# A change to a kernel

A Trainium2 kernel in raw Bass. Each change is traced through the code before it is run; then its result is given, and at the end why.

## The inputs

From the reference program:

~~~python
kernel_name = 'mk_decoder_postln_d1_seqx_r8_88a288'
~~~

The reference program's inputs, by name, type and shape:

~~~text
x: float32 [32, 64, 128]
ctx_1024: float32 [32, 64, 128]
mask_BxS2_fk1: float32 [32, 64]
L0_attn_W_aiv: float32 [128, 3072]
L0_attn_decay_bias: float32 [1024]
L0_attn_W_mix: float32 [1024, 128]
L0_attn_b_mix: float32 [128]
L0_xattn_Wp: float32 [128, 128]
L0_xattn_bp: float32 [128]
L0_ffn_routing_W: float32 [8, 128]
L0_ffn_expert_bias: float32 [8]
L0_ffn_sW1: float32 [128, 64]
L0_ffn_sb1: float32 [64]
L0_ffn_sW2: float32 [64, 128]
L0_ffn_sb2: float32 [128]
L0_ffn_rW1: float32 [8, 128, 64]
L0_ffn_rb1: float32 [8, 64]
L0_ffn_rW2: float32 [8, 64, 128]
L0_ffn_rb2: float32 [8, 128]
~~~

## The kernel

This version passes the check below. Parts that the changes do not touch are left out, as marked.

~~~python
import concourse.bass as bass
from concourse import mybir
from contextlib import ExitStack
def decoder_layer(nc, x, ctx_in, mask, w_aiv, decay_bias, w_mix, b_mix, wp, bp, routing_w,
                  expert_bias, s_w1, s_b1, s_w2, s_b2, r_w1, r_b1, r_w2, r_b2, out):
    F32, BF16, U32 = mybir.dt.float32, mybir.dt.bfloat16, mybir.dt.uint32
    ALU, ACT, AXX = mybir.AluOpType, mybir.ActivationFunctionType, mybir.AxisListType.X
    B, S, D = x.shape
    P = 128
    SEQ_T = P // S
    TILES = B * S // P
    TG = 4
    GROUPS = TILES // TG
    TOK = TG * P
    SEQ_G = TG * SEQ_T
    REC = w_mix.shape[0]
    CT = REC // P
    PAD = S + 1
    LEN = SEQ_G * PAD
    NH = 16
    DK = D // NH
    HH = NH // 2
    PAIRS = HH // 2
    UNITS = 2 * TG
    VC = DK + 1
    E, HID = r_b1.shape
    MT = E * HID // P
# ... lines 28 to 30 left out
    with ExitStack() as stack:
        def sb(name, shape, dt=F32):
            return stack.enter_context(nc.sbuf_tensor(name, shape, dt))
        def sem(name):
            return stack.enter_context(nc.semaphore(name))
        x_nat = sb("x_nat", [P, TILES, D])
        ctx_nat = sb("ctx_nat", [P, TILES, D])
        ctx_key = sb("ctx_key", [P, B, D])
# ... lines 39 to 47 left out
        NV = CT + MT + 1 + TILES
# ... lines 49 to 52 left out
        mask_key = sb("mask_key", [P, B])
# ... lines 54 to 56 left out
        bias_bc = sb("bias_bc", [P, 2 * D + E])
        ones_row = sb("ones_row", [1, P])
        ident = sb("ident", [P, P])
        kmask = sb("kmask", [P, HH])
        sel = sb("sel", [E + 1, MT, P])
        ind = sb("ind", [SEQ_T, P], BF16)
        iota_i = sb("iota_i", [P, TG * E], mybir.dt.int32)
        iota_f = sb("iota_f", [P, TG, E])
        restart = sb("restart", [P, LEN])
        xT = sb("xT", [P, TILES * P])
        cT = sb("cT", [P, TILES, P])
        a_buf = sb("a_buf", [P, CT, LEN])
        q_buf = sb("q_buf", [P, CT, LEN])
# ... lines 70 to 81 stand in the diff
        rden = sb("rden", [P, 2, NH])
        rdenm = sb("rdenm", [P, 2, NH])
# ... lines 84 to 90 stand in the diff
        top_i = sb("top_i", [P, TG, 8], U32)
        top_f = sb("top_f", [P, TG, 8])
        rt = [sb(f"rt{n}", [P, TG, E]) for n in range(12)]
        cf = sb("cf", [P, TG, E + 1])
        cfT = sb("cfT", [E + 1, TOK])
# ... lines 96 to 102 stand in the diff
        ZA, ZI, ZV, SC, TR, PV, CB, MX = bank
        x_in = [sem(f"x_in{g}") for g in range(GROUPS)]
        ctx_in_s = [sem(f"ctx_in{g}") for g in range(GROUPS)]
        key_in = sem("key_in")
        waiv_in = [sem(f"waiv_in{n}") for n in range(4)]
        small_in = sem("small_in")
        w_in = sem("w_in")
        out_done = sem("out_done")
# ... lines 111 to 115 left out
        prep_copied = sem("prep_copied")
        xb_made = sem("xb_made")
        za_ready, zi_ready, zv_ready = sem("za_ready"), sem("zi_ready"), sem("zv_ready")
        a_made, i_made, a2_made, s_made = sem("a_made"), sem("i_made"), sem("a2_made"), sem("s_made")
        a_clamped, iv_made, g_made = sem("a_clamped"), sem("iv_made"), sem("g_made")
        sig_made, u_made, h_made = sem("sig_made"), sem("u_made"), sem("h_made")
# ... lines 122 to 128 left out
        x1T_ready, x1T_made = sem("x1T_ready"), sem("x1T_made")
        kexp_made, v2_made = sem("kexp_made"), sem("v2_made")
        score_ready, max_made, shifted = sem("score_ready"), sem("max_made"), sem("shifted")
        exp_made, pT_ready, pT_made, pv_ready = sem("exp_made"), sem("pT_ready"), sem("pT_made"), sem("pv_ready")
# ... lines 133 to 135 left out
        x2T_ready, x2T_made = sem("x2T_ready"), sem("x2T_made")
        lg_ready, lg_made = sem("lg_ready"), sem("lg_made")
        top_made, topi_made, topf_made = sem("top_made"), sem("topi_made"), sem("topf_made")
        nabs_made, expl_made, ln1p_made = sem("nabs_made"), sem("expl_made"), sem("ln1p_made")
        route_step = sem("route_step")
        sp_made, act_made, cf_made = sem("sp_made"), sem("act_made"), sem("cf_made")
        cfT_ready, cfT_made = sem("cfT_ready"), sem("cfT_made")
# ... lines 143 to 148 left out
        PREP = ["vec", "mask", "x0", "wp", "rw", "bias"] + [f"x{g}" for g in range(1, GROUPS)] + \
               [f"c{g}" for g in range(GROUPS)]
        prep_at = lambda name: PREP.index(name) + 1
        prep_bank = lambda n: (SC, MX, TR, PV)[n % 4]
        PREP_BIAS, PREP_ALL = prep_at("bias"), len(PREP)
        PREP_X = [prep_at(f"x{g}") for g in range(GROUPS)]
        EARLY = prep_at("x0")
        SMALL = 12
# ... lines 157 to 163 stand in the diff
        tile = lambda ap, t: ap[:, t * P:(t + 1) * P]
        def head_start(engine, *sems):
            for s in sems:
                engine.sem_inc(s, 1)
        def groups(body, engine):
            body(0, None, None)
            body(1, 0, None)
            with engine.Fori(2, GROUPS) as i:
                body(i, i - 1, i - 2)
            body(None, GROUPS - 1, GROUPS - 2)
            body(None, None, GROUPS - 1)
        first = lambda g: isinstance(g, int) and g == 0
        block = stack.enter_context(nc.Block())
        @block.sync
        def _(sp):
            sp.sem_inc(out_done, 16)
# ... lines 180 to 207 left out
        def _(pool):
# ... lines 209 to 217 left out
            for half in range(2):
# ... lines 219 to 222 left out
                step(nc.gpsimd.affine_select(out=km, in_=km, compare_op=ALU.is_ge, fill=0.0, base=DK - 1,
                                             pattern=[[DK, HH]], channel_multiplier=-1))
            step(nc.gpsimd.memset(sel[:, :, :], 0.0))
            nc.gpsimd.affine_select(out=sel[:, :, :].rearrange("e m (b h) -> e m b h", b=2),
                                    in_=sel[:, :, :].rearrange("e m (b h) -> e m b h", b=2),
                                    compare_op=ALU.not_equal, fill=1.0, base=0,
                                    pattern=[[-2, MT], [-1, 2], [0, HID]], channel_multiplier=1).then_inc(const_made, 1)
            step(nc.gpsimd.memset(ind[:, :], 0.0))
            nc.gpsimd.affine_select(out=ind[:, :].rearrange("b (c q) -> b c q", c=SEQ_T),
                                    in_=ind[:, :].rearrange("b (c q) -> b c q", c=SEQ_T),
                                    compare_op=ALU.not_equal, fill=1.0, base=0,
                                    pattern=[[-1, SEQ_T], [0, S]], channel_multiplier=1).then_inc(const_made, 1)
            nc.gpsimd.iota(iota_i[:, :], pattern=[[0, TG], [1, E]], base=0, channel_multiplier=0).then_inc(const_made, 1)
            for n in range(TG):
# ... lines 237 to 269 stand in the diff
                name, to = PREP[n], prep_bank(n)
                if n >= 4:
                    pe.wait_ge(prep_copied, n - 3)
                if name == "vec":
                    pe.wait_ge(small_in, 16 * SMALL)
                    pe.wait_ge(dve_const, 1)
                    last = nc.tensor.transpose(to[:, 0:NV], vec_rows[:, :], ident[0:NV, 0:NV])
                elif name == "mask":
                    last = nc.tensor.transpose(to[:, 0:B], mask_rows[:, :, :].rearrange("b c s -> b (c s)"), ident[0:B, 0:B])
                elif name == "wp":
                    last = nc.tensor.transpose(to[:, 0:D], wp_nat[:, :], ident[:, :])
                elif name == "rw":
                    last = nc.tensor.transpose(to[:, 0:E], rw_nat[:, :], ident[0:E, 0:E])
                elif name == "bias":
                    pe.wait_ge(dve_const, 2)
                    last = nc.tensor.matmul(to[:, 0:2 * D + E], ones_row[:, :], row_bias[:, :], start=True, stop=True)
                else:
                    src, came = (x_nat, x_in) if name[0] == "x" else (ctx_nat, ctx_in_s)
                    g = int(name[1:])
                    pe.wait_ge(came[g], 16)
                    for t in range(TG):
                        last = nc.tensor.transpose(tile(to, t), src[:, g * TG + t, :], ident[:, :])
                last.then_inc(prep_tr, 1)
            def project(g, ct):
                if first(g):
                    pe.wait_ge(waiv_in[ct // 2], 16)
                for p, (z, ready) in enumerate(((ZA, za_ready), (ZI, zi_ready), (ZV, zv_ready))):
                    if not (first(g) and ct == 0):
                        pe.wait_ge((a_made, i_made, iv_made)[p], g * CT + ct)
                    nc.tensor.matmul(z[:, :], waiv_sb[:, p, ct * P:(ct + 1) * P], xT[:, bass.ds(g * TOK, TOK)],
                                     start=True, stop=True).then_inc(ready, 1)
            def mix(gA, gC, ct):
# ... lines 302 to 310 left out
                last = nc.tensor.matmul(CB[:, :], wmix_sb[:, ct, :], states, start=(ct == 0), stop=(ct == CT - 1))
                if ct == CT - 1:
                    last.then_inc(mix_ready, 1)
            def turn_mix(g):
                pe.wait_ge(mixT_made, g + 1)
                for t in range(TG):
                    last = nc.tensor.transpose(tile(CB, t), tile(mixT, t), ident[:, :])
                last.then_inc(mix_turned, 1)
            def scores(g, u):
                t, half = divmod(u, 2)
                if u == 0:
                    pe.wait_ge(x1T_made, g + 1)
                if half == 0:
                    pe.wait_ge(kexp_made, g * TG + t + 1)
                if u:
                    pe.wait_ge(shifted, g * UNITS + u)
                elif not first(g):
                    pe.wait_ge(res_made[2], g)
                pe.nop(nofuse=True)
                nc.tensor.matmul(SC[:, :], ind[:, :],
                                 key_bias[:, bass.ds(g * TG + t, 1), :].to_broadcast([SEQ_T, HH, S]),
                                 start=True, stop=False, skip_group_check=True)
                rows = slice(half * S, (half + 1) * S)
                for b in range(SEQ_T):
                    last = nc.tensor.matmul(SC[b * S:(b + 1) * S, :], x1T[rows, t * P + b * S:t * P + (b + 1) * S],
                                            kexp[t % 2][rows, :, b * S:(b + 1) * S],
                                            start=False, stop=True, skip_group_check=True)
                last.then_inc(score_ready, 1)
            def turn_probs(g, u):
# ... lines 340 to 346 stand in the diff
                pe.wait_ge(pT_made, g * UNITS + u + 1 + 1)
                if half == 0:
                    pe.wait_ge(v2_made, 2 * (g * TG + t + 1) + 1)
                    pe.wait_ge(attn_made, g * TG + t + 1)
                for p in range(PAIRS):
                    pair = half * PAIRS + p
                    for b in range(SEQ_T):
                        last = nc.tensor.matmul(PV[b * S:(b + 1) * S, pair * 2 * VC:(pair + 1) * 2 * VC],
                                                probT[u % 2][:, p * P + b * S:p * P + (b + 1) * S],
                                                v2[t][:, b, pair, :], start=True, stop=True)
                last.then_inc(pv_ready, 1)
            def turn(to, src):
                for t in range(TG):
                    last = nc.tensor.transpose(tile(to, t), src[:, t, :], ident[:, :])
# ... lines 361 to 365 left out
            def out_proj(g):
                pe.wait_ge(attnT_made, g + 1)
                pe.wait_ge(shifted, g * UNITS + UNITS)
                for t in range(TG):
                    nc.tensor.matmul(tile(SC, t), ones_row[:, :], row_bias[:, D:2 * D], start=True, stop=False)
                    last = nc.tensor.matmul(tile(SC, t), tile(attnT, t), wpT[:, :], start=False, stop=True)
                last.then_inc(wp_ready, 1)
            def turn_x2(g):
                pe.wait_ge(xn_made[2], g * TG + TG + 1)
                pe.wait_ge(res_made[3], g + 1)
                turn(MX, x2).then_inc(x2T_ready, 1)
            def logits(gB, g):
                pe.wait_ge(x2T_made, g + 1)
                if gB is not None:
                    pe.wait_ge(res_made[1], gB + 1)
                for t in range(TG):
                    last = nc.tensor.matmul(CB[:, t * E:(t + 1) * E], tile(x2T, t), rwT[:, :], start=True, stop=True)
                last.then_inc(lg_ready, 1)
            def hidden(g, m):
                width = P if m < MT else HID
                if m == 1:
                    pe.wait_ge(lg_made, g + 1)
                elif m >= 2:
                    pe.wait_ge(silu_made, g * (MT + 1) + m - 1 + 1)
                nc.tensor.matmul((MX, CB)[m % 2][0:width, :], w1_sb[:, m * P:m * P + width], x2T[:, :],
                                 start=True, stop=True).then_inc(hid_ready, 1)
            def turn_cf(g):
                pe.wait_ge(cf_made, g + 1)
                pe.wait_ge(silu_made, g * (MT + 1) + MT + 1)
                for t in range(TG):
                    last = nc.tensor.transpose(CB[0:E + 1, t * P:(t + 1) * P], cf[:, t, :], ident[:, :])
                last.then_inc(cfT_ready, 1)
            def spread_cf(g, m):
                if m == 0:
                    pe.wait_ge(cfT_made, g + 1)
                else:
                    pe.wait_ge(hw_made, g * MT + m + 1)
                nc.tensor.matmul(CB[:, :], sel[:, m, :], cfT[:, :], start=True, stop=True).then_inc(cb_ready, 1)
            def experts_out(g, parts):
                for part in parts:
# ... lines 406 to 409 left out
                    for t in range(TG):
                        if part == 0:
                            lhsT, rhs = tile(cfT, t), b2_sb[:, :]
                        elif part == 1:
                            lhsT, rhs = tile(hs[0:HID, MT, :], t), w2_sb[0:HID, MT, :]
                        else:
                            lhsT, rhs = tile(hw[:, part - 2, :], t), w2_sb[:, part - 2, :]
                        last = nc.tensor.matmul(tile(MX, t), lhsT, rhs, start=(part == 0 and t == 0),
                                                stop=(part == MT + 1), skip_group_check=True)
                    if part == MT + 1:
                        last.then_inc(y_ready, 1)
            def turn_x1(g):
                pe.wait_ge(xn_made[1], g * TG + TG + 1)
                if first(g):
                    pe.wait_ge(prep_copied, PREP_ALL)
                else:
                    pe.wait_ge(attnT_made, g)
# ... lines 427 to 498 stand in the diff
                mixes(6)
                if Bs:
                    out_proj(gB)
                mixes(7)
                if A:
                    turn_mix(gA)
            head_start(pe, score_ready, pT_ready, pv_ready, attnT_ready, x1T_ready)
# ... lines 506 to 509 left out
            pe.wait_ge(prep_copied, EARLY)
            groups(iteration, pe)
        @block.scalar
        def _(act):
# ... lines 514 to 529 left out
            def prep_copy(n):
                name, src = PREP[n], prep_bank(n)
                dst = {"vec": vec[:, :], "mask": mask_key[:, :], "wp": wpT[:, :], "rw": rwT[:, :], "bias": bias_bc[:, :]}.get(name)
                if dst is None:
                    g = int(name[1:])
                    dst = xT[:, g * TOK:(g + 1) * TOK] if name[0] == "x" else flat(cT[:, g * TG:(g + 1) * TG, :])
                act.wait_ge(prep_tr, n + 1)
                nc.scalar.activation(dst, src[:, 0:dst.shape[1]], ACT.Copy).then_inc(prep_copied, 1)
            def gates(g, ct):
                act.wait_ge(za_ready, g * CT + ct + 1)
                if not first(g):
                    act.wait_ge(h_made, (g - 1) * CT + ct + 1)
                nc.scalar.activation(seqs(a_buf, ct), toks(ZA[:, :]), ACT.Sigmoid, bias=vec[:, ct:ct + 1]).then_inc(a_made, 1)
                act.wait_ge(zi_ready, g * CT + ct + 1)
# ... lines 544 to 560 stand in the diff
                nc.scalar.activation(probT[u % 2][:, :], TR[:, :], ACT.Copy).then_inc(pT_made, 1)
            def deviation(n, g):
                act.wait_ge(mv_made[n], g * TG + TG)
                act.wait_ge(rstd_made[n], g + 1)
                nc.scalar.activation(norm_sb[n][2][:, :], norm_sb[n][1][:, :, 1], ACT.Sqrt,
                                     bias=eps_col[:, :]).then_inc(dev_made[n], 1)
            def iteration(gA, gB, gC):
                A, Bs, C = gA is not None, gB is not None, gC is not None
                if C:
# ... lines 570 to 623 stand in the diff
                    deviation(3, gC)
                if A:
                    act.wait_ge(mix_ready, gA + 1)
                    if Bs:
                        act.wait_ge(score_ready, (gB + 1) * UNITS + 1)
                    nc.scalar.activation(mixT[:, :], CB[:, :], ACT.Copy).then_inc(mixT_made, 1)
            def silu(g, m):
                width = P if m < MT else HID
                act.wait_ge(hid_ready, g * (MT + 1) + m + 1)
                nc.scalar.activation(hs[0:width, m, :], (MX, CB)[m % 2][0:width, :], ACT.Silu,
                                     bias=vec[0:width, R_B1 + m:R_B1 + m + 1]).then_inc(silu_made, 1)
            for n in range(EARLY):
                prep_copy(n)
            act.wait_ge(prep_copied, EARLY)
# ... lines 638 to 640 left out
        def _(dve):
# ... lines 642 to 658 left out
            def clamp_gate(g, ct):
                dve.wait_ge(a_made, g * CT + ct + 1)
                nc.vector.tensor_scalar(seqs(a_buf, ct), seqs(a_buf, ct), TINY, 1.0, ALU.max, ALU.min).then_inc(a_clamped, 1)
                dve.wait_ge(i_made, g * CT + ct + 1)
                dve.wait_ge(zv_ready, g * CT + ct + 1)
                nc.vector.tensor_tensor(iv_buf[:, ct, :], ZV[:, :], iv_buf[:, ct, :], ALU.mult).then_inc(iv_made, 1)
            def scan_decay(g, ct):
                dve.wait_ge(a_clamped, g * CT + ct + 1)
                if not first(g) and ct == 0:
                    dve.wait_ge(mix_ready, g)
                nc.vector.tensor_tensor_scan(h_buf[:, ct, :], a_buf[:, ct, :], restart[:, :], 0.0,
                                             ALU.mult, ALU.add).then_inc(g_made, 1)
            def scan_state(g, ct):
                at = g * CT + ct + 1
                dve.wait_ge(s_made, at)
                dve.wait_ge(iv_made, at)
                nc.vector.scalar_tensor_tensor(seqs(q_buf, ct), seqs(q_buf, ct), CLAMP, toks(iv_buf[:, ct, :]),
                                               ALU.max, ALU.mult).then_inc(sig_made, 1)
                dve.wait_ge(sig_made, at)
                dve.wait_ge(g_made, at)
                nc.vector.scalar_tensor_tensor(q_buf[:, ct, :], h_buf[:, ct, :], 1.0, q_buf[:, ct, :],
                                               ALU.min, ALU.mult).then_inc(u_made, 1)
                dve.wait_ge(u_made, at)
                nc.vector.tensor_tensor_scan(h_buf[:, ct, :], a_buf[:, ct, :], q_buf[:, ct, :], 0.0,
                                             ALU.mult, ALU.add).then_inc(h_made, 1)
            def shift(g, u):
                s3 = lambda a: a.rearrange("p (h k) -> p h k", k=S)
# ... lines 686 to 693 stand in the diff
                pv = PV[:, 0:NH * VC].rearrange("p (h c) -> p h c", c=VC)
                dve.wait_ge(pv_ready, g * UNITS + 2 * t + 2 + 1)
                nc.vector.reciprocal(rden[:, t % 2, :], pv[:, :, DK]).then_inc(rden_made, 1)
                dve.wait_ge(rden_made, g * TG + t + 1)
                dve.wait_ge(maskq_made, g + 1)
                nc.vector.tensor_scalar(rdenm[:, t % 2, :], rden[:, t % 2, :], mask_q[:, t:t + 1], None,
                                        ALU.mult).then_inc(rdenm_made, 1)
# ... lines 701 to 703 left out
                nc.vector.tensor_tensor(attn[:, t, :].rearrange("p (h c) -> p h c", c=DK), pv[:, :, 0:DK],
                                        rdenm[:, t % 2, :].unsqueeze(2).to_broadcast([P, NH, DK]),
                                        ALU.mult).then_inc(attn_made, 1)
# ... lines 707 to 716 left out
            def normalise(n, g, r, xn):
                st, mv, ln, rs = norm_sb[n]
                dve.wait_ge(dev_made[n], g + 2)
                nc.vector.reciprocal(rs[:, :], ln[:, :]).then_inc(rstd_made[n], 1)
                dve.wait_ge(rstd_made[n], g + 2)
                for t in range(TG):
                    nc.vector.tensor_scalar(xn[:, t, :], r[:, t, :], mv[:, t, 0:1], rs[:, t:t + 1],
# ... lines 724 to 739 stand in the diff
                last.then_inc(res_made[2], 1)
                stats(2, g, r2)
            def route_logits(g):
                dve.wait_ge(lg_ready, g + 1)
                nc.vector.tensor_tensor(lg[:, :, :], CB[:, 0:TG * E].rearrange("p (t e) -> p t e", e=E),
                                        bias_bc[:, None, 2 * D:].to_broadcast([P, TG, E]), ALU.add).then_inc(lg_made, 1)
                dve.wait_ge(lg_made, g + 1)
                nc.vector.scalar_tensor_tensor(rt[0][:, :, :], lg[:, :, :], -1.0, lg[:, :, :], ALU.mult, ALU.min).then_inc(nabs_made, 1)
# ... lines 748 to 756 left out
            def route_log(g):
# ... lines 758 to 773 left out
            def route_softplus(g):
                dve.wait_ge(ln1p_made, g + 1)
                dve.wait_ge(route_step, g * ROUTE + 5)
                nc.vector.tensor_tensor(rt[3][:, :, :], rt[3][:, :, :], rc[:, :, :], ALU.mult).then_inc(pick_step, 1)
                dve.wait_ge(pick_step, g * PICK + 4)
                nc.vector.tensor_tensor(rt[3][:, :, :], rt[3][:, :, :], rt[11][:, :, :], ALU.add).then_inc(pick_step, 1)
                dve.wait_ge(pick_step, g * PICK + 5)
                nc.vector.tensor_tensor(rt[3][:, :, :], rt[3][:, :, :], e[:, :, :], ALU.mult).then_inc(pick_step, 1)
                dve.wait_ge(pick_step, g * PICK + 6)
                nc.vector.scalar_tensor_tensor(rt[8][:, :, :], lg[:, :, :], 0.0, rt[3][:, :, :], ALU.max, ALU.add).then_inc(sp_made, 1)
            def route_combine(g):
                dve.wait_ge(act_made, g + 1)
                nc.vector.tensor_tensor(cf[:, :, 0:E], rt[9][:, :, :], rt[10][:, :, :], ALU.mult).then_inc(cf_made, 1)
            def weigh(g, m):
                dve.wait_ge(cb_ready, g * MT + m + 1)
                dve.wait_ge(silu_made, g * (MT + 1) + m + 1 + 1)
# ... lines 790 to 799 stand in the diff
                if C:
                    normalise(2, gC, r2, x2)
                if Bs:
# ... lines 803 to 853 stand in the diff
                    residual2(gB)
                if A:
                    residual1(gA)
                if C:
                    norm3(gC)
            groups(iteration, dve)
# ... lines 860 to 881 left out
~~~

## The check

Each version is built for the chip and then run in the instruction-level simulator with its race detector on. The run must end, and the outputs must be finite and agree with the reference within bounds. A version can fail by a data race, a semaphore race, a deadlock, NaN or inf, wrong values, a read of memory that it has not written, or a refusal by the build. The simulator fills memory that was never written with NaN and refuses most reads of bytes that still belong to an earlier tile.

## Change 1, to the kernel above

~~~diff
--- before.py
+++ after.py
@@ -70,12 +70,13 @@
         h_buf = sb("h_buf", [P, CT, LEN])
         iv_buf = sb("iv_buf", [P, CT, TOK])
         r1 = sb("r1", [P, TG, D])
-        x1 = sb("x1", [P, TG, D])
+        x1 = r1
         x1T = sb("x1T", [P, TOK])
         mixT = x1T
         kexp = [sb(f"kexp{n}", [P, HH, P]) for n in range(2)]
         v2 = [sb(f"v2{n}", [P, SEQ_T, HH, 2 * VC]) for n in range(TG)]
-        prob = [sb(f"prob{n}", [P, HH * S]) for n in range(2)]
+        PB = 4
+        prob = [sb(f"prob{n}", [P, HH * S]) for n in range(PB)]
         probT = [sb(f"probT{n}", [P, HH * S]) for n in range(2)]
         smax = sb("smax", [P, 2, HH])
         mask_q = sb("mask_q", [P, TG])
@@ -84,7 +85,7 @@
         attn = sb("attn", [P, TG, D])
         attnT = sb("attnT", [P, TOK])
         r2 = sb("r2", [P, TG, D])
-        x2 = sb("x2", [P, TG, D])
+        x2 = r2
         x2T = sb("x2T", [P, TOK])
         lg = sb("lg", [P, TG, E])
         top = sb("top", [P, TG, 8])
@@ -96,7 +97,7 @@
         hs = sb("hs", [P, MT + 1, TOK])
         hw = ctx_nat[:, :, :].rearrange("p (m t) d -> p m (t d)", m=MT)
         r3 = sb("r3", [P, TG, D])
-        y_out = sb("y_out", [P, TG, D])
+        y_out = r3
         norm_sb = {n: (sb(f"st{n}", [P, TG, 6]), sb(f"mv{n}", [P, TG, 2]),
                        sb(f"ln{n}", [P, TG]), sb(f"rstd{n}", [P, TG])) for n in (1, 2, 3)}
         bank = [stack.enter_context(nc.psum_tensor(f"bank{n}", [P, 512], F32)) for n in range(8)]
@@ -157,7 +158,6 @@
         DVE_CONSTS = 8
         ROUTE = 5
         PICK = 6
-        SQRT_AT = ((), (0, 1, 2, 3), (4, 5), (6, 7))
         seqs = lambda buf, ct: buf[:, ct, :].rearrange("p (s k) -> p s k", k=PAD)[:, :, 1:PAD]
         flat = lambda ap: ap.rearrange("p t d -> p (t d)")
         toks = lambda ap: ap.rearrange("p (s k) -> p s k", k=S)
@@ -237,33 +237,52 @@
                 step(nc.gpsimd.memset(v2[n][:, :, :, :], 0.0))
                 step(nc.gpsimd.memset(v2[n][0:S, :, :, DK:VC], 1.0))
                 step(nc.gpsimd.memset(v2[n][S:P, :, :, VC + DK:2 * VC], 1.0))
-            for g in range(GROUPS):
-                pool.wait_ge(prep_copied, PREP_BIAS)
-                pool.wait_ge(prep_copied, PREP_X[g])
-                xg = x_nat[:, g * TG:(g + 1) * TG, :]
-                nc.gpsimd.tensor_tensor(xg, xg, bias_bc[:, None, 0:D].to_broadcast([P, TG, D]),
-                                        ALU.add).then_inc(xb_made, 1)
-            pool.wait_ge(prep_copied, PREP_ALL)
-            pool.wait_ge(key_in, 32)
-            with pool.Fori(0, GROUPS) as g:
-                for t in range(TG):
-                    n = t % 2
-                    pool.wait_ge(score_ready, g * UNITS + max(0, 2 * (t - 1)) + 1)
-                    pool.wait_ge(v2_made, 2 * (g * TG + t) + 1)
-                    nc.gpsimd.tensor_tensor(kexp[n][:, :, :],
-                                            cT[:, bass.ds(g * TG + t, 1), :].to_broadcast([P, HH, P]),
-                                            kmask[:, :, None].to_broadcast([P, HH, P]), ALU.mult).then_inc(kexp_made, 1)
-                    pool.wait_ge(pv_ready, g * UNITS + 1)
-                    pool.wait_ge(kexp_made, g * TG + t + 1)
-                    for half in range(2):
-                        if half:
-                            pool.wait_ge(v2_made, 2 * (g * TG + t) + 1 + 1)
-                        rows = slice(half * S, (half + 1) * S)
-                        seq = bass.ds((g * TG + t) * SEQ_T, SEQ_T)
-                        src = ctx_key[rows, seq, :].rearrange("k b (n h d) -> k b n h d", h=2, d=DK)[:, :, :, half, :]
-                        nc.gpsimd.tensor_tensor(v2[t][rows, :, :, half * VC:half * VC + DK], src,
-                                                mask_key[rows, seq][:, :, None, None].to_broadcast([S, SEQ_T, HH, DK]),
-                                                ALU.mult).then_inc(v2_made, 1)
+            def square(g, ct):
+                pool.wait_ge(a_clamped, g * CT + ct + 1)
+                if not first(g):
+                    pool.wait_ge(h_made, (g - 1) * CT + ct + 1)
+                nc.gpsimd.tensor_tensor(seqs(q_buf, ct), seqs(a_buf, ct), seqs(a_buf, ct), ALU.mult).then_inc(a2_made, 1)
+            def keys(g, t):
+                if not (first(g) and t < 2):
+                    pool.wait_ge(score_ready, g * UNITS + 2 * (t - 1) + 1)
+                nc.gpsimd.tensor_tensor(kexp[t % 2][:, :, :],
+                                        cT[:, bass.ds(g * TG + t, 1), :].to_broadcast([P, HH, P]),
+                                        kmask[:, :, None].to_broadcast([P, HH, P]), ALU.mult).then_inc(kexp_made, 1)
+            def values2(g, t):
+                if not first(g):
+                    pool.wait_ge(pv_ready, (g - 1) * UNITS + 2 * t + 2 + 1)
+                pool.wait_ge(kexp_made, g * TG + t + 1)
+                for half in range(2):
+                    rows = slice(half * S, (half + 1) * S)
+                    seq = bass.ds((g * TG + t) * SEQ_T, SEQ_T)
+                    src = ctx_key[rows, seq, :].rearrange("k b (n h d) -> k b n h d", h=2, d=DK)[:, :, :, half, :]
+                    nc.gpsimd.tensor_tensor(v2[t][rows, :, :, half * VC:half * VC + DK], src,
+                                            mask_key[rows, seq][:, :, None, None].to_broadcast([S, SEQ_T, HH, DK]),
+                                            ALU.mult).then_inc(v2_made, 1)
+                    pool.wait_ge(v2_made, 2 * (g * TG + t) + half + 1 + 1)
+            def iteration(gA, gB, gC):
+                A, Bs = gA is not None, gB is not None
+                for q in range(TG):
+                    if A:
+                        square(gA, 2 * q)
+                        square(gA, 2 * q + 1)
+                    if Bs and q < 2:
+                        keys(gB, q + 2)
+                        values2(gB, q + 2)
+                if first(gA):
+                    for g in range(GROUPS):
+                        pool.wait_ge(prep_copied, PREP_BIAS)
+                        pool.wait_ge(prep_copied, PREP_X[g])
+                        xg = x_nat[:, g * TG:(g + 1) * TG, :]
+                        nc.gpsimd.tensor_tensor(xg, xg, bias_bc[:, None, 0:D].to_broadcast([P, TG, D]),
+                                                ALU.add).then_inc(xb_made, 1)
+                    pool.wait_ge(prep_copied, PREP_ALL)
+                    pool.wait_ge(key_in, 32)
+                if A:
+                    for t in range(2):
+                        keys(gA, t)
+                        values2(gA, t)
+            groups(iteration, pool)
         @block.tensor
         def _(pe):
             def prep(n):
@@ -340,7 +359,7 @@
                 pe.wait_ge(exp_made, g * UNITS + u + 1)
                 pe.wait_ge(pT_made, g * UNITS + u + 1)
                 for p in range(PAIRS):
-                    last = nc.tensor.transpose(tile(TR, p), tile(prob[u % 2], p), ident[:, :])
+                    last = nc.tensor.transpose(tile(TR, p), tile(prob[u % PB], p), ident[:, :])
                 last.then_inc(pT_ready, 1)
             def values(g, u):
                 t, half = divmod(u, 2)
@@ -427,72 +446,100 @@
                 turn(TR, x1).then_inc(x1T_ready, 1)
             def iteration(gA, gB, gC):
                 A, Bs, C = gA is not None, gB is not None, gC is not None
-                for q in range(TG):
-                    if A:
-                        project(gA, 2 * q)
-                    if q == 0:
-                        if C:
-                            turn_x2(gC)
-                        if Bs:
-                            turn_x1(gB)
-                    if q and Bs:
-                        scores(gB, 2 * q)
-                        turn_probs(gB, 2 * q - 2)
-                    if C and q == 1:
-                        hidden(gC, 0)
-                        hidden(gC, 1)
-                    if C and q == 2:
-                        turn_cf(gC)
-                    if C and q == 3:
-                        spread_cf(gC, 2)
-                        experts_out(gC, (2,))
-                    if A:
-                        project(gA, 2 * q + 1)
-                    if q == 0:
-                        if Bs:
-                            scores(gB, 0)
-                        if C:
-                            logits(gB, gC)
-                    if Bs:
-                        scores(gB, 2 * q + 1)
-                    if q and Bs:
-                        turn_probs(gB, 2 * q - 1)
-                        values(gB, 2 * q - 2)
-                    if C and q == 1:
-                        hidden(gC, 2)
-                    if C and q == 2:
-                        spread_cf(gC, 0)
-                        experts_out(gC, (0,))
-                    if C and q == 3:
-                        spread_cf(gC, 3)
-                    if q and Bs:
-                        values(gB, 2 * q - 1)
-                    if C and q == 1:
-                        hidden(gC, 3)
-                        hidden(gC, 4)
-                    if C and q == 2:
-                        spread_cf(gC, 1)
-                        experts_out(gC, (1,))
-                    if C and q == 3:
-                        experts_out(gC, (3, 4))
+                if A:
+                    project(gA, 0)
+                if C:
+                    turn_x2(gC)
+                if Bs:
+                    turn_x1(gB)
+                if A:
+                    project(gA, 1)
+                if Bs:
+                    scores(gB, 0)
+                if C:
+                    logits(gB, gC)
+                if A:
+                    project(gA, 2)
+                if Bs:
+                    scores(gB, 1)
+                if A:
+                    project(gA, 3)
+                if Bs:
+                    scores(gB, 2)
+                if C:
+                    hidden(gC, 0)
+                    hidden(gC, 1)
+                if Bs:
+                    scores(gB, 3)
+                if A:
+                    project(gA, 4)
+                if Bs:
+                    turn_probs(gB, 0)
+                    scores(gB, 4)
+                    turn_probs(gB, 1)
+                    values(gB, 0)
+                if A:
+                    project(gA, 5)
+                if Bs:
+                    values(gB, 1)
+                    turn_probs(gB, 2)
+                    scores(gB, 5)
+                if A:
+                    project(gA, 6)
+                if Bs:
+                    turn_probs(gB, 3)
+                    values(gB, 2)
+                    scores(gB, 6)
+                if C:
+                    hidden(gC, 2)
+                if Bs:
+                    values(gB, 3)
+                if C:
+                    hidden(gC, 3)
+                    hidden(gC, 4)
+                    turn_cf(gC)
+                if A:
+                    project(gA, 7)
+                if C:
+                    spread_cf(gC, 0)
+                if Bs:
+                    scores(gB, 7)
+                if C:
+                    experts_out(gC, (0,))
+                    spread_cf(gC, 1)
+                    experts_out(gC, (1,))
+                    spread_cf(gC, 2)
+                    experts_out(gC, (2,))
                 if first(gA):
                     for n in range(EARLY, len(PREP)):
                         prep(n)
                     pe.wait_ge(w_in, 16 * 6)
                     pe.wait_ge(const_made, 3)
                     pe.wait_ge(kb_made, 2)
+                if Bs:
+                    turn_probs(gB, 4)
+                if C:
+                    spread_cf(gC, 3)
+                    experts_out(gC, (3,))
+                if Bs:
+                    turn_probs(gB, 5)
+                    values(gB, 4)
                 mixes = lambda *cts: [mix(gA, gC, ct) for ct in cts if A]
-                if Bs:
-                    turn_probs(gB, UNITS - 2)
                 mixes(0, 1)
                 if Bs:
-                    turn_probs(gB, UNITS - 1)
-                    values(gB, UNITS - 2)
+                    turn_probs(gB, 6)
+                    values(gB, 5)
+                if C:
+                    experts_out(gC, (4,))
+                mixes(2)
+                if Bs:
+                    turn_probs(gB, 7)
+                    values(gB, 6)
                 if C:
                     experts_out(gC, (5,))
-                mixes(2, 3)
-                if Bs:
-                    values(gB, UNITS - 1)
+                mixes(3)
+                if Bs:
+                    values(gB, 7)
                 mixes(4, 5)
                 if Bs:
                     turn_attn(gB)
@@ -544,17 +591,12 @@
                 if not first(g):
                     act.wait_ge(sig_made, (g - 1) * CT + ct + 1)
                 nc.scalar.activation(iv_buf[:, ct, :], ZI[:, :], ACT.Sigmoid).then_inc(i_made, 1)
-            def square(g, ct):
-                act.wait_ge(a_clamped, g * CT + ct + 1)
-                if not first(g):
-                    act.wait_ge(h_made, (g - 1) * CT + ct + 1)
-                nc.scalar.activation(seqs(q_buf, ct), seqs(a_buf, ct), ACT.Square).then_inc(a2_made, 1)
             def gate_sqrt(g, ct):
                 act.wait_ge(a2_made, g * CT + ct + 1)
                 nc.scalar.activation(seqs(q_buf, ct), seqs(q_buf, ct), ACT.Sqrt, bias=1.0, scale=-1.0).then_inc(s_made, 1)
             def exps(g, u):
                 act.wait_ge(shifted, g * UNITS + u + 1)
-                nc.scalar.activation(prob[u % 2][:, :], prob[u % 2][:, :], ACT.Exp).then_inc(exp_made, 1)
+                nc.scalar.activation(prob[u % PB][:, :], prob[u % PB][:, :], ACT.Exp).then_inc(exp_made, 1)
             def probs_turned(g, u):
                 act.wait_ge(pT_ready, g * UNITS + u + 1 + 1)
                 act.wait_ge(pv_ready, g * UNITS + max(0, u - 1) + 1)
@@ -570,54 +612,65 @@
                     deviation(2, gC)
                 if Bs:
                     deviation(1, gB)
-                for q in range(TG):
+                if A:
+                    gates(gA, 0)
+                if C:
+                    act.wait_ge(x2T_ready, gC + 1)
+                    nc.scalar.activation(x2T[:, :], MX[:, :], ACT.Copy).then_inc(x2T_made, 1)
+                if Bs:
+                    act.wait_ge(x1T_ready, gB + 2)
+                    nc.scalar.activation(x1T[:, :], TR[:, :], ACT.Copy).then_inc(x1T_made, 1)
+                if A:
+                    for ct in (1, 2, 3):
+                        gates(gA, ct)
+                if Bs or C:
+                    nc.scalar.preload_act_table_set("natural_log_exp_and_others")
+                if C:
+                    act.wait_ge(nabs_made, gC + 1)
+                    nc.scalar.activation(rt[1][:, :, :], rt[0][:, :, :], ACT.Exp).then_inc(expl_made, 1)
+                if Bs:
+                    for u in range(4):
+                        exps(gB, u)
+                if C:
+                    act.wait_ge(route_step, gC * ROUTE + 1)
+                    nc.scalar.activation(rt[3][:, :, :], rt[2][:, :, :], ACT.Ln).then_inc(ln1p_made, 1)
+                for n in range(2):
+                    if Bs:
+                        probs_turned(gB, n)
                     if A:
-                        gates(gA, 2 * q)
-                    if Bs and q:
-                        probs_turned(gB, 2 * q - 2)
-                    if q == 0:
-                        if C:
-                            act.wait_ge(x2T_ready, gC + 1)
-                            nc.scalar.activation(x2T[:, :], MX[:, :], ACT.Copy).then_inc(x2T_made, 1)
-                        if Bs:
-                            act.wait_ge(x1T_ready, gB + 2)
-                            nc.scalar.activation(x1T[:, :], TR[:, :], ACT.Copy).then_inc(x1T_made, 1)
-                    if C and q == 2:
-                        act.wait_ge(cfT_ready, gC + 1)
-                        nc.scalar.activation(cfT[:, :], CB[0:E + 1, :], ACT.Copy).then_inc(cfT_made, 1)
+                        gate_sqrt(gA, 2 * n)
+                        gate_sqrt(gA, 2 * n + 1)
+                if C:
+                    act.wait_ge(sp_made, gC + 1)
+                    nc.scalar.activation(rt[9][:, :, :], rt[8][:, :, :], ACT.Sqrt).then_inc(act_made, 1)
+                for n in range(2):
                     if A:
-                        gates(gA, 2 * q + 1)
-                    if Bs and q:
-                        probs_turned(gB, 2 * q - 1)
-                    if C and q == 1:
-                        for m in range(MT + 1):
-                            silu(gC, m)
-                    if Bs or (C and q == 1):
-                        nc.scalar.preload_act_table_set("natural_log_exp_and_others")
+                        gates(gA, 4 + n)
                     if Bs:
-                        exps(gB, 2 * q)
-                    if C and q == 1:
-                        act.wait_ge(nabs_made, gC + 1)
-                        nc.scalar.activation(rt[1][:, :, :], rt[0][:, :, :], ACT.Exp).then_inc(expl_made, 1)
+                        probs_turned(gB, 2 + n)
+                if C:
+                    for m in range(MT + 1):
+                        silu(gC, m)
+                if A:
+                    gates(gA, 6)
+                if C:
+                    act.wait_ge(cfT_ready, gC + 1)
+                    nc.scalar.activation(cfT[:, :], CB[0:E + 1, :], ACT.Copy).then_inc(cfT_made, 1)
+                if A:
+                    gates(gA, 7)
+                if Bs:
+                    nc.scalar.preload_act_table_set("natural_log_exp_and_others")
+                    for u in range(4, 8):
+                        exps(gB, u)
+                for n in range(4):
                     if Bs:
-                        exps(gB, 2 * q + 1)
-                    if C and q == 1:
-                        act.wait_ge(route_step, gC * ROUTE + 1)
-                        nc.scalar.activation(rt[3][:, :, :], rt[2][:, :, :], ACT.Ln).then_inc(ln1p_made, 1)
+                        probs_turned(gB, 4 + n)
                     if A:
-                        square(gA, 2 * q)
-                        square(gA, 2 * q + 1)
-                        for ct in SQRT_AT[q]:
-                            gate_sqrt(gA, ct)
-                    if C and q == 1:
-                        act.wait_ge(sp_made, gC + 1)
-                        nc.scalar.activation(rt[9][:, :, :], rt[8][:, :, :], ACT.Sqrt).then_inc(act_made, 1)
+                        gate_sqrt(gA, 4 + n)
                 if first(gA):
                     for n in range(EARLY, len(PREP)):
                         prep_copy(n)
                 if Bs:
-                    probs_turned(gB, UNITS - 2)
-                    probs_turned(gB, UNITS - 1)
                     act.wait_ge(attnT_ready, gB + 2)
                     nc.scalar.activation(attnT[:, :], TR[:, :], ACT.Copy).then_inc(attnT_made, 1)
                 if C:
@@ -686,8 +739,8 @@
                 dve.wait_ge(score_ready, g * UNITS + u + 1 + 1)
                 nc.vector.tensor_reduce(smax[:, u % 2, :], s3(SC[:, :]), AXX, ALU.max).then_inc(max_made, 1)
                 dve.wait_ge(max_made, g * UNITS + u + 1)
-                dve.wait_ge(pT_ready, g * UNITS + max(0, u - 1) + 1)
-                nc.vector.tensor_tensor(s3(prob[u % 2][:, :]), s3(SC[:, :]),
+                dve.wait_ge(pT_ready, g * UNITS + max(0, u - PB + 1) + 1)
+                nc.vector.tensor_tensor(s3(prob[u % PB][:, :]), s3(SC[:, :]),
                                         smax[:, u % 2, :].unsqueeze(2).to_broadcast([P, HH, S]),
                                         ALU.subtract).then_inc(shifted, 1)
             def attend(g, t):
@@ -724,16 +777,18 @@
                                             ALU.subtract, ALU.mult).then_inc(xn_made[n], 1)
             def residual1(g):
                 dve.wait_ge(mix_turned, g + 1)
+                dve.wait_ge(x1T_ready, g + 1)
                 dve.wait_ge(xb_made, g + 1)
                 nc.vector.tensor_tensor(flat(r1[:, :, :]), CB[:, :],
                                         x_nat[:, bass.ds(g * TG, TG), :].rearrange("p t d -> p (t d)"),
                                         ALU.add).then_inc(res_made[1], 1)
                 stats(1, g, r1)
             def norm1(g):
-                dve.wait_ge(x1T_ready, g + 1)
                 normalise(1, g, r1, x1)
             def residual2(g):
                 dve.wait_ge(wp_ready, g + 1)
+                if not first(g):
+                    dve.wait_ge(x2T_ready, g)
                 for t in range(TG):
                     last = nc.vector.scalar_tensor_tensor(r2[:, t, :], tile(SC, t), mask_q[:, t:t + 1], x1[:, t, :],
                                                           ALU.mult, ALU.add)
@@ -790,10 +845,10 @@
                 nc.vector.tensor_tensor(hw[:, m, :], CB[:, :], hs[:, m, :], ALU.mult).then_inc(hw_made, 1)
             def residual3(g):
                 dve.wait_ge(y_ready, g + 1)
+                dve.wait_ge(out_done, 16 * g + 16)
                 nc.vector.tensor_tensor(flat(r3[:, :, :]), MX[:, :], flat(x2[:, :, :]), ALU.add).then_inc(res_made[3], 1)
                 stats(3, g, r3)
             def norm3(g):
-                dve.wait_ge(out_done, 16 * g + 16)
                 normalise(3, g, r3, y_out)
             def iteration(gA, gB, gC):
                 A, Bs, C = gA is not None, gB is not None, gC is not None
@@ -803,51 +858,46 @@
                     norm1(gB)
                     dve.wait_ge(prep_copied, PREP_ALL)
                     nc.vector.tensor_copy(mask_q[:, :], vec[:, bass.ds(R_MASK + gB * TG, TG)]).then_inc(maskq_made, 1)
-                for q in range(TG):
-                    for n in (2 * q, 2 * q + 1):
-                        if A:
-                            clamp_gate(gA, n)
-                        if C and n == 4:
-                            route_combine(gC)
+                for n in range(CT):
+                    if Bs and n == 6:
+                        attend(gB, 0)
+                    if A:
+                        clamp_gate(gA, n)
+                    if C and n == 1:
+                        route_logits(gC)
+                    if C and n == 3:
+                        route_log(gC)
+                    if C and n == 5:
+                        route_combine(gC)
+                    if Bs:
+                        shift(gB, n)
+                    if A:
+                        scan_decay(gA, n)
+                    if C and n == 3:
+                        route_softplus(gC)
+                    if n == 7:
+                        if C:
+                            weigh(gC, 0)
                         if Bs:
-                            if n % 2 == 0 and q >= 2:
-                                attend(gB, q - 2)
-                            if q:
-                                shift(gB, n)
-                        if C and n == 7:
-                            weigh(gC, 2)
-                    if q == 0:
-                        if Bs:
-                            shift(gB, 0)
-                            shift(gB, 1)
+                            attend(gB, 1)
                         if C:
-                            route_logits(gC)
-                    if C and q == 1:
-                        route_log(gC)
-                    if A:
-                        scan_decay(gA, 2 * q)
-                        scan_decay(gA, 2 * q + 1)
-                    if C and q == 1:
-                        route_softplus(gC)
-                    if C and q == 2:
-                        weigh(gC, 0)
-                    if A and q >= 2:
-                        for ct in SQRT_AT[q - 1][:2]:
-                            scan_state(gA, ct)
-                    if C and q == 2:
-                        weigh(gC, 1)
-                    if C and q == 3:
-                        weigh(gC, 3)
-                    if A and q >= 2:
-                        for ct in SQRT_AT[q - 1][2:]:
-                            scan_state(gA, ct)
+                            weigh(gC, 1)
+                    if A and n >= 4:
+                        scan_state(gA, n - 4)
+                if C:
+                    weigh(gC, 2)
+                    weigh(gC, 3)
+                if A:
+                    scan_state(gA, 4)
+                    scan_state(gA, 5)
                 if Bs:
                     attend(gB, 2)
                 if A:
                     scan_state(gA, 6)
+                if Bs:
+                    attend(gB, 3)
+                if A:
                     scan_state(gA, 7)
-                if Bs:
-                    attend(gB, 3)
                 if C:
                     residual3(gC)
                 if Bs:
~~~

### Trace

1. Hunks, in order.
   - `x1 = r1`, `x2 = r2`, `y_out = r3`; `prob` grows from 2 to `PB = 4` buffers.
   - `SQRT_AT` goes.
   - Pool: the key/value loop becomes `keys`/`values2` inside `groups(iteration, pool)`, with `square` added (`q_buf`, `a_buf`, `a2_made`) and the `xb_made` adds moved after the first squares.
   - PE: `prob[u % PB]`, and a new issue order.
   - ACT: `square` removed, exps in batches of four, new order.
   - DVE: `shift` waits on `pT_ready` with `u - PB + 1`; the `x1T_ready` wait moves to `residual1`, an `x2T_ready` wait is added to `residual2`, and the `out_done` wait moves to `residual3`; new order.

2. Space and operands. `HH*S` is 512 fp32, 2 KiB per `prob`, so +4 KiB; three `[P, 4, 128]` tiles leave, -6 KiB. `square` on Pool has SBUF operands only. The Trainium skill's GPSIMD page bars PSUM for that engine, and no new Pool operand is a bank.

3. Does the in-place norm 1 lose data? `normalise(1, g, r1, x1)` reads and writes the same element, after `dev_made`, which follows `mv_made`, so the statistics are finished. The next writer is `residual1(gA)`, with `dve.wait_ge(x1T_ready, g + 1)`. With the head start of 1, g=1 needs 2, which is `turn_x1(0)` done; g=0 needs 1, met at once. The other printed reader of `x1`, `residual2(gB)`, precedes it on the DVE, with `stats(2, ...)` between. Closed.

4. `x2 = r2`. `normalise(2, gC)` runs at the top of the iteration and `residual2(gB)` near its end. Readers: `turn_x2(gC)` and `residual3(gC)`. The wait is `x2T_ready >= g` with g = gC+1; ACT itself uses `x2T_ready, gC + 1` with no head start, so this means `turn_x2(gC)` is done. `residual3` is issued earlier on the DVE, its statistics in between. Nothing is lost.

5. `y_out = r3`. `residual3(g)` waits for `out_done >= 16*g+16`; `sp.sem_inc(out_done, 16)` is the head start, so g=2 needs 48: outputs 0 and 1 landed. The full count is awaited, as the DMA page of the Trainium skill requires.

6. Four `prob` buffers. `shift(u)` overwrites unit u-4. At u=4 the wait is 8g+2: head start plus `turn_probs(0)`. At u=7 it is 8g+5: units 0..3. At u=0..3 it is 8g+1: the whole previous group. Exp is in place after `shifted`, and the transposes wait on `exp_made`. `probT` keeps two buffers: `probs_turned(u)` waits on `pv_ready` 8g+u, meaning values up to u-2. Exact.

7. Pool indices. `keys(g, t)` waits for `score_ready >= 8g+2(t-1)+1`. t=2: 8g+3, scores 0 and 1, the last users of `kexp[0]`. t=3: 8g+5. For t=0, g=1: 7, scores 0..5 of group 0. For t=1: 9, all eight. `values2(g, t)` waits for `pv_ready` 8(g-1)+2t+3: units 2t and 2t+1 of the last group. The post-wait `v2_made` 2(4g+t)+half+2 matches the reader's 2(4g+t+1)+1. Order by t stays 0,1 then 2,3 an iteration later, so counts remain monotonic.

8. `square` on Pool: `a_clamped` orders its read and `h_made` of g-1 frees `q_buf`. `gate_sqrt` waits for `a2_made`. The next `gates` on `a_buf` waits for `h_made`, which lies behind `s_made` and so behind the square. No read is left exposed.

9. First trip for deadlock. ACT: gates 0..3, sqrt 0..3, gates 4..7, sqrt 4..7, prep copies. DVE reaches `scan_state(0)` at n=4 after clamp 4; gates 4 needs only sqrt 3, thus clamp 3. Pool then waits for `PREP_BIAS`; PE issues the preps after project 7 and before the mixes. `residual1(0)` needs `xb_made` 1, available after the prep copies. No cycle.

10. Middle trip, first half. hidden(1) needs `route_logits` at n=1, which needs `logits`, issued after scores 0. Scores 3 follows; DVE n=3 needs `expl_made`, and ACT's Exp follows gates 3. Ln needs `route_log`, exps 3 needs shift 3, and both precede `route_softplus`. Scores 4 needs keys(2): scores 1 and squares 0,1. `turn_probs(1)` needs `probs_turned(0)`, after Ln. gates 4 needs sqrt 3 and `sp_made`, both reachable.

11. Does `values(2)` before `scores(6)` close a ring? It needs `attend(0)`, at the head of n=6, after shift 5; scores 5 and project 6 are earlier on PE, and values 0,1 are done. Then clamp 6 needs gates 6, behind silu 0..4. These need hidden 2..4, whose own needs are silu 0..2 and, for values 3, `probs_turned(3)`, which precedes silu. Project 7 then needs clamp 6, which needs neither project 7 nor scores 7. The ring stays open.

12. Second half. Spread 1 needs weigh 0, after shift 7; scores 7 is issued before spread 1. attend 1 needs values 2,3, both earlier. exps 4..7 need shift 7. `turn_probs(5)` needs `probs_turned(4)`, which needs values 2. values 4 needs attend 1. values 6 needs attend 2, behind states 4,5; sqrt 5 follows `probs_turned(5)`, which needs only `turn_probs(5)` and values 3. attend 2 needs values 4,5, both issued before values 6. sqrt 6 follows `probs_turned(6)`, and `turn_probs(7)` precedes values 6. attend 3 comes after state 6 and needs values 7, issued before mixes 4. It drains.

13. Banks. TR alternates by `pT_made`, 8g+u+1. The first turn follows the x1T copy through `x1T_made` in scores 0. CB runs logits, hidden 1, hidden 3, cf, spreads, mix; `lg_made`, `silu_made`, `cfT_made` and `hw_made` sit between. The waits of `mix` and of `experts_out` are left out, and their order relative to the spreads is kept. MX accumulates parts 0..5 with one `start`, and the interleaved mixes target CB.

14. Last trips. `body(None, G-1, G-2)` still gives Pool keys 2,3; `body(None, None, G-1)` gives it nothing. ACT still loads its table, as `Bs or C` holds. Both drain.

15. Forecast: every moved buffer has a count that fits and no cyclic wait appears. The riskiest new access is `residual1` overwriting `r1`, still `x1` to the transposes; `dve.wait_ge(x1T_ready, g + 1)` closes it. The remaining doubt lies in the left-out waits. A pass is expected.

Verdict before the run: it passes the check (chance of passing: 84 in 100).

### Result

The version passed the check.

## Why change 1 passed

A near version failed with a data race:

~~~text
RaceCondition: Serialization hazard (Pool instruction with Q7 core 4 reading SBUF partitions 64-79 then Pool instruction with Q7 core 0 reading SBUF partitions 64-79): the earlier instruction is Pool instruction #43 and engine Pool is only synchronized with Pool instructions through #38 when the current instruction issues; two Q7 cores both reading, or both writing, the same 16 SBUF partitions at the same time can corrupt data and hang the Pool engine (seen on trn2 hardware). Make the Pool engine wait for the earlier instruction's completion before it issues the current one.
Earlier instruction:
[cut]
~~~

From that version to this one:

~~~diff
--- before.py
+++ after.py
@@ -252,4 +252,5 @@
                 if not first(g):
                     pool.wait_ge(pv_ready, (g - 1) * UNITS + 2 * t + 2 + 1)
+                pool.wait_ge(kexp_made, g * TG + t + 1)
                 for half in range(2):
                     rows = slice(half * S, (half + 1) * S)
@@ -259,4 +260,5 @@
                                             mask_key[rows, seq][:, :, None, None].to_broadcast([S, SEQ_T, HH, DK]),
                                             ALU.mult).then_inc(v2_made, 1)
+                    pool.wait_ge(v2_made, 2 * (g * TG + t) + half + 1 + 1)
             def iteration(gA, gB, gC):
                 A, Bs = gA is not None, gB is not None
@@ -858,4 +860,6 @@
                     nc.vector.tensor_copy(mask_q[:, :], vec[:, bass.ds(R_MASK + gB * TG, TG)]).then_inc(maskq_made, 1)
                 for n in range(CT):
+                    if Bs and n == 6:
+                        attend(gB, 0)
                     if A:
                         clamp_gate(gA, n)
@@ -866,6 +870,4 @@
                     if C and n == 5:
                         route_combine(gC)
-                    if Bs and n == 6:
-                        attend(gB, 0)
                     if Bs:
                         shift(gB, n)
~~~

The version holds because the moved Pool block keeps its completion waits. `keys` and `square` run from partition 0, so core 4 handles partitions 64-79. The `half = 1` operation of `values2` starts at 64, so core 0 handles those same partitions. That is the likely pair in the message, which does not name the operations. Between them now stand `pool.wait_ge(kexp_made, g * TG + t + 1)` before the halves and `pool.wait_ge(v2_made, 2 * (g * TG + t) + half + 1 + 1)` after each half. With the head start of 1, the second wait means that this half has finished. It also covers the next full-width `square` or `keys`.

The near version lacked both lines, and its Pool was synchronized only through #38 when an operation conflicting with #43 issued. The diff also moves `attend(gB, 0)` from after `clamp_gate(gA, 6)` to before it. The message does not concern that move, but by the code it opens a ring: `values(gB, 2)` waits for attend 0, while clamp 6 needs gates 6, which ACT runs after `silu(gC, 2)`, and that needs `hidden(gC, 2)`, issued after `values(gB, 2)`. The kernel before the change had equivalent waits: the same `kexp_made` wait before the halves, and `v2_made` waits before each `kexp` write and before half 1.

The rule comes from the message: two Q7 cores must not read, or both write, the same 16 partitions at once. The Trainium skill's GPSIMD page adds that consecutive Pool instructions are no barrier between cores. The message calls the hazard real on trn2; this version was not run on a chip.

The trace in hindsight. The forecast was right, but the trace never tested the Q7-core overlap, the risk that the near version's run exposed. Step 7 quoted the `v2_made` wait and recounted it correctly, 2(4g+t)+half+2, yet used it only to match the PE reader. Step 8 checked only buffer order. Step 15 named `residual1` as riskiest.

One step is false in a detail. Step 6, "`probs_turned(u)` waits on `pv_ready` 8g+u", holds for u of 1 or more; at u=0 the value is 8g+1, the whole previous group.

Steps 3 to 5 and step 11 recount correctly. Step 13 leaned on the unprinted waits of `mix` and `experts_out`; the pass settles that doubt for the simulator, along with the doubt in step 15.

To carry over. When Pool work is moved or interleaved, list each operand's start partition; where a full-width operation neighbours one starting at partition 64, require a Pool wait on the earlier one's completion, in both directions, even if they share no written bytes.
